# A change to a kernel

A Trainium2 kernel in raw Bass. Each change is traced through the code before it is run; then its result is given, and at the end why.

## The inputs

From the reference program:

~~~python
kernel_name = 'mk_seq_postln_d1_jaxref_r4_cb6094'
_drawn_inputs = setup_inputs
def setup_inputs(seed: int=0):
    np.random.seed(seed)
    _w = jnp.asarray
    def _L0_attn_setup():
        import jax, jax.numpy as jnp
        import numpy as np
        B, T, D = (4, 1024, 256)
        def _rmsnorm(y, w):
            return y * jax.lax.rsqrt(jnp.mean(y * y, axis=-1, keepdims=True) + 1e-06) * w
        key = jax.random.key(seed)
        ks = jax.random.split(key, 6)
        std = np.sqrt(2.0 / D).astype(np.float32)
        return {'x': jax.random.normal(ks[0], (B, T, D), dtype=jnp.float32), 'Wr': jax.random.normal(ks[1], (D, D), dtype=jnp.float32) * std, 'Wk': jax.random.normal(ks[2], (D, D), dtype=jnp.float32) * std, 'Wv': jax.random.normal(ks[3], (D, D), dtype=jnp.float32) * std, 'Wo': jax.random.normal(ks[4], (D, D), dtype=jnp.float32) * std, 'decay': jnp.ones((D,), dtype=jnp.float32) * 0.99, 'ln_w': jnp.ones((D,), dtype=jnp.float32)}
    _L0_attn_in = _L0_attn_setup()
    def _L0_ffn_setup():
        import jax, jax.numpy as jnp
        import numpy as np
        def _binarize(w):
            alpha = jax.lax.stop_gradient(jnp.mean(jnp.abs(w), axis=1, keepdims=True))
            bw = alpha * jnp.sign(w)
            return w + jax.lax.stop_gradient(bw - w)
        key = jax.random.key(seed)
        k1, k2, k3, k4, k5 = jax.random.split(key, 5)
        D, H = (256, 1024)
        x = jax.random.normal(k1, (64, 196, D), dtype=jnp.float32)
        w1 = jax.random.normal(k2, (H, D), dtype=jnp.float32) * 0.02
        b1 = jax.random.normal(k3, (H,), dtype=jnp.float32) * 0.02
        w2 = jax.random.normal(k4, (D, H), dtype=jnp.float32) * 0.02
        b2 = jax.random.normal(k5, (D,), dtype=jnp.float32) * 0.02
        return {'x': x, 'w1': w1, 'b1': b1, 'w2': w2, 'b2': b2}
    _L0_ffn_in = _L0_ffn_setup()
    _d = {'L0_attn_x': _L0_attn_in['x'], 'L0_attn_Wr': _L0_attn_in['Wr'], 'L0_attn_Wk': _L0_attn_in['Wk'], 'L0_attn_Wv': _L0_attn_in['Wv'], 'L0_attn_Wo': _L0_attn_in['Wo'], 'L0_attn_decay': _L0_attn_in['decay'], 'L0_attn_ln_w': _L0_attn_in['ln_w'], 'L0_ffn_w1': _L0_ffn_in['w1'], 'L0_ffn_b1': _L0_ffn_in['b1'], 'L0_ffn_w2': _L0_ffn_in['w2'], 'L0_ffn_b2': _L0_ffn_in['b2']}
    _x0 = _d['L0_attn_x']
    _d['L0_attn_x'] = jax.random.normal(jax.random.fold_in(jax.random.key(seed), 1), (8, 2048, 256), dtype=_x0.dtype)
    del _x0
    return _d
def setup_inputs(seed=0):
    import zlib
    import numpy as np
    out = dict(_drawn_inputs(seed))
    spreads = {'L0_attn_decay': (0.9900000095367432, 0.2), 'L0_attn_ln_w': (1.0, 0.2)}
    factors = {'L0_ffn_b1': 8.0, 'L0_ffn_b2': 2.923}
    for name, (base, spread) in spreads.items():
        noise = np.random.default_rng([zlib.crc32(name.encode()), seed]).standard_normal(out[name].shape)
        drawn = base * np.exp(spread * noise) if base else spread * noise
        out[name] = jnp.asarray(drawn.astype(out[name].dtype))
    for name, factor in factors.items():
        out[name] = (out[name] * factor).astype(out[name].dtype)
    return out
~~~

## The kernel

This version passes the check below. Parts that the changes do not touch are left out, as marked.

~~~python
import concourse.bass as bass
from concourse import mybir
from contextlib import ExitStack
P = 128
def postln_layer_kernel(nc, x, Wr, Wk, Wv, Wo, decay, ln_w, w1, b1, w2, b2, out):
    fp32, fp16, bf16 = mybir.dt.float32, mybir.dt.float16, mybir.dt.bfloat16
    ALU, ACT, AX = mybir.AluOpType, mybir.ActivationFunctionType, mybir.AxisListType
    B, T, D = x.shape
    H = w1.shape[0]
    CH = 512
    CPB = T // CH
    NCH = B * CPB
    TT = CH // P
    DC = D // P
    HC = H // P
    TOP = 16384.0
# ... lines 17 to 20 left out
    TINY = 1e-30
    EPS_RMS, EPS_LN = 1e-6, 1e-5
# ... lines 23 to 25 left out
    out_v = out.rearrange("b (c tt p) d -> (b c) p tt d", c=CPB, p=P)
    ctx = ExitStack()
    with ctx:
        def sb(name, shape, dt=fp32):
            return ctx.enter_context(nc.sbuf_tensor(name, shape, dt))
        def sem(name):
            return ctx.enter_context(nc.semaphore(name))
        ident = sb("ident", [P, P])
        ident16 = sb("ident16", [P, P], fp16)
        ones_col = sb("ones_col", [P, 1])
        ones_sq = sb("ones_sq", [P, P])
        ones_16 = sb("ones_16", [P, P], bf16)
        proj_hi = sb("proj_hi", [P, 3, DC, D], fp16)
        proj_lo = sb("proj_lo", [P, 3, DC, D], fp16)
        wo_hi = sb("wo_hi", [P, DC, D], fp16)
        wo_lo = sb("wo_lo", [P, DC, D], fp16)
        wo_inv = sb("wo_inv", [P, 1])
        w1T = sb("w1T", [P, DC, H], fp16)
# ... lines 44 to 50 stand in the diff
        w_inv = sb("w_inv", [P, 3])
        proj_in = sb("proj_in", [P, 3, DC, D])
        wo_in = sb("wo_in", [P, DC, D])
        w1_in = sb("w1_in", [P, HC, D])
# ... lines 55 to 64 left out
        alpha1 = sb("alpha1", [P, HC])
        alpha2 = sb("alpha2", [P, DC])
# ... lines 67 to 72 stand in the diff
        r_tanh = sb("r_tanh", [P, DC, CH])
        k_sb = sb("k_sb", [P, DC, CH])
        kvg = sb("kvg", [P, DC, CH])
        state = [sb(f"state{n}", [P, DC, CH]) for n in range(2)]
        y = sb("y", [P, DC, CH])
        y_hi = sb("y_hi", [P, DC, CH], fp16)
        y_lo = sb("y_lo", [P, DC, CH], fp16)
        bounds = sb("bounds", [P, DC + 1])
# ... lines 81 to 93 left out
        res = [sb(f"res{n}", [P, TT, D]) for n in range(CPB)]
        x1_st = sb("x1_st", [P, 2, TT, D], fp16)
        x1_t = sb("x1_t", [P, 2, TT, DC, P], fp16)
        x1_hi, x1_lo = x1_t[:, 0], x1_t[:, 1]
# ... lines 98 to 104 stand in the diff
        z_rstd = sb("z_rstd", [P, TT])
        z_neg = sb("z_neg", [P, TT])
        z_shift = sb("z_shift", [P, TT])
        warm = sb("warm", [P, 1])
# ... lines 109 to 114 stand in the diff
        ps_f = ctx.enter_context(nc.psum_tensor("ps_f", [P, 2, CH], fp32))
        ps_r = ctx.enter_context(nc.psum_tensor("ps_r", [P, 3, CH], fp32))
        ps_s = ctx.enter_context(nc.psum_tensor("ps_s", [P, CH], fp32))
        f1_bank = [ps_f[:, 0, :], ps_f[:, 1, :], ps_r[:, 2, :]]
# ... lines 119 to 130 stand in the diff
        s_small_in, s_decay_in = sem("small_in_s"), sem("decay_in_s")
        s_zeroed, s_ident, s_const = sem("zeroed_s"), sem("ident_s"), sem("const_s")
        s_wmax, s_wsum = sem("wmax_s"), sem("wsum_s")
        s_setup_pe, s_setup_ev, s_setup_v, s_setup_a = (sem(n) for n in ("setup_pe", "setup_ev", "setup_v", "setup_a"))
        s_sgn, s_sgn2, s_wcopy, s_ready = sem("sgn_s"), sem("sgn2_s"), sem("wcopy_s"), sem("weights_ready_s")
        s_winv, s_wscl, s_proj_hi, s_alpha = sem("winv_s"), sem("wscl_s"), sem("proj_hi_s"), sem("alpha_s")
        s_clip = sem("clip_s")
# ... lines 138 to 144 stand in the diff
        s_scan, s_y, s_ysq, s_ysqs = sem("scan_s"), sem("y_s"), sem("ysq_s"), sem("ysqs_s")
        s_yq, s_yq2, s_yscl, s_yinv, s_yinv2, s_yh, s_yl = (sem(n) for n in (
            "yq_s", "yq2_s", "yscl_s", "yinv_s", "yinv2_s", "yh_s", "yl_s"))
        s_bounds, s_xbounds = sem("bounds_s"), sem("xbounds_s")
        s_sums, s_root = sem("sums_s"), sem("root_s")
        s_o, s_ms, s_rms, s_u = sem("o_s"), sem("ms_s"), sem("rms_s"), sem("u_s")
        s_ust, s_umv, s_uve, s_urstd = sem("ust_s"), sem("umv_s"), sem("uve_s"), sem("urstd_s")
        s_x1, s_t1, s_x1h, s_x1l, s_x1t = sem("x1_s"), sem("t1_s"), sem("x1h_s"), sem("x1l_s"), sem("x1t_s")
# ... lines 153 to 159 stand in the diff
        def stand_alone(eng):
            eng.sem_inc(s_passed[eng is nc.vector], 1)
        def steps_of(eng, prologue, step):
            prologue()
            with eng.Fori(0, B - 1) as b:
# ... lines 165 to 168 left out
        def flat(t):
            return t.rearrange("p tt dc t -> p tt (dc t)")
        def banks(t):
            return t.rearrange("p a (b d) -> p (a b) d", d=D)
        def tile_groups(left):
            n = HC // 2 if left > 2 else 1
# ... lines 175 to 181 stand in the diff
            def load(c, b, j):
                sp.dma_start(x_in[j][:, :, :], x_v[c]).then_inc(s_x_in[j], 16)
            for n in range(CPB):
                sp.sem_inc(s_stored[n], 16)
            sp.sem_inc(s_zout, TT)
            sp.sem_inc(s_xt, 16)
            sp.sem_inc(s_x1t, 16)
# ... lines 189 to 197 left out
            def transpose(dst, src):
                return sp.dma_start(dst[:, :, :, :, :].rearrange("p s tt dc t -> p (s tt dc) t"),
                                    src[:, :, :, :].rearrange("p s tt d -> p (s tt d)"), transpose=True)
            def step(i, b, j, left):
# ... lines 202 to 204 left out
                if left > 2:
                    sp.wait_ge(s_x1l, i + 2)
                    sp.wait_ge(s_f1, HC * i + HC)
                    sp.sem_inc(s_issued, 1)
                    transpose(x1_t, x1_st).then_inc(s_x1t, 16)
                if left > 3:
                    sp.wait_ge(s_xl, i + 4)
# ... lines 212 to 222 stand in the diff
                for tt in range(TT):
                    for dc in range(DC):
                        last = nc.tensor.transpose(banks(dst)[:, tt, dc * P:(dc + 1) * P],
                                                   src[:, tt, dc * P:(dc + 1) * P], ident[:, :])
# ... lines 227 to 258 left out
            def O(c, k, last_chunk=False):
                dst = o_last if last_chunk else o_tok
                pe.wait_ge(s_ysqs, c + 1)
                for tt in range(TT):
                    last = nc.tensor.matmul(ps_s[:, tt:tt + 1], y_sqs[:, tt * P:(tt + 1) * P], ones_col[:, :],
                                            start=True, stop=True)
                last.then_inc(s_sums, 1)
# ... lines 266 to 272 stand in the diff
                    n = 0
                    for dc in range(DC):
                        for yy, w in ((y_hi, wo_hi), (y_hi, wo_lo), (y_lo, wo_hi)):
# ... lines 276 to 282 stand in the diff
                    pe.wait_ge(s_gelu, HC * c)
                transposes(ps_f[:, :, :], res[j], c).then_inc(s_t1, 1)
            def F1(c, left, tiles=range(HC), moved=False, gates=2):
                if moved:
                    pe.wait_ge(s_x1t, 16 * c + 16)
                pe.wait_ge(s_x1h, c + 1)
                pe.wait_ge(s_x1l, c + 1)
                for hc in tiles:
                    if hc == 0 and moved:
                        pe.wait_ge(s_gelu, HC * c)
                    if hc == NF - 1:
                        pe.wait_ge(s_r, DC * c + DC * min(left, gates))
                    if hc >= NF:
                        pe.wait_ge(s_gelu, HC * c + hc - NF + 1)
                    for dc in range(DC):
                        for n, xx in enumerate((x1_hi, x1_lo)):
                            last = nc.tensor.matmul(f1_bank[hc % NF], w1T[:, dc, hc * P:(hc + 1) * P],
                                                    xx[:, :, dc, :], start=(dc == 0 and n == 0),
# ... lines 301 to 307 stand in the diff
                pe.wait_ge(s_ysq, 2 * c + 2)
                if left > 3:
                    pe.wait_ge(s_xtmp, c + 2)
                nc.tensor.matmul(ps_bounds[:, 0:DC], ones_16[:, :], bounds_16[:, 0:DC], start=True,
                                 stop=True).then_inc(s_bounds, 1)
            def sum_wmax(dst, m, n, maxima):
# ... lines 314 to 343 stand in the diff
                    for ec in range(DC):
                        last = nc.tensor.transpose(proj_bank[n][:, dc * D + ec * P:dc * D + (ec + 1) * P],
                                                   proj_in[:, n, ec, dc * P:(dc + 1) * P], ident[:, :])
                last.then_inc(s_setup_pe, 1)
            def wo_transposes():
                pe.wait_ge(s_wo_in, 16)
                for dc in range(DC):
                    for ec in range(DC):
                        last = nc.tensor.transpose(ps_f[:, 1, dc * D + ec * P:dc * D + (ec + 1) * P],
# ... lines 353 to 374 left out
            def prologue():
# ... lines 376 to 413 left out
                sum_wmax(ps_wmax[:, 5:6], 5, 1, 6)
                F1(0, NCH, range(NF))
# ... lines 416 to 448 stand in the diff
                    F1(i + 1, left - 1, range(2, HC))
            steps_of(pe, prologue, step)
        @block.scalar
        def _(act):
            def xh(c, j, slot=0):
                act.wait_ge(s_tx, c + 1)
                act.wait_ge(s_xscl, c + 1)
                nc.scalar.activation(flat(x_split[slot][0]), banks(x_bank[slot][:, 0:DC, :]), ACT.Copy,
                                     scale=x_scl[:, j, 0:1]).then_inc(s_xh, 1)
# ... lines 458 to 476 left out
            def x1h_rows(c, j):
                act.wait_ge(s_x1, TT * c + TT)
                act.wait_ge(s_x1t, 16 * c)
                nc.scalar.activation(x1_st[:, 0], res[j][:, :, :], ACT.Copy, scale=X1S).then_inc(s_x1h, 1)
            def x1h(c, nth):
                act.wait_ge(s_t1, nth)
                nc.scalar.activation(flat(x1_hi), banks(ps_f[:, :, :]), ACT.Copy, scale=X1S).then_inc(s_x1h, 1)
            def gelu(c, tiles=range(HC)):
                for hc in tiles:
                    act.wait_ge(s_f1, HC * c + hc + 1)
# ... lines 487 to 500 stand in the diff
                act.wait_ge(s_gelu, HC * c + part.stop)
                nc.scalar.activation(hid_hi[:, part, :], hid[:, part, :], ACT.Copy,
                                     scale=hid_scale[:, :]).then_inc(s_hh, part.stop - part.start)
            act.dma_start(dec_c[:, 0, :], decay.rearrange("(c p) -> p c", p=P),
                          allow_slow_non_contiguous=True).then_inc(s_decay_in, 16)
            act.dma_start(lnw_c[:, :], ln_w.rearrange("(c p) -> p c", p=P),
# ... lines 507 to 516 stand in the diff
            for n in range(3):
                act.wait_ge(s_setup_pe, n + 1)
                act.wait_ge(s_wscl, n + 1)
                nc.scalar.activation(proj_hi[:, n].rearrange("p c e -> p (c e)"), proj_bank[n], ACT.Copy,
                                     scale=w_scl[:, n:n + 1]).then_inc(s_proj_hi, 1)
            def clip_table(n):
                cols = slice(n * CH, (n + 1) * CH)
# ... lines 524 to 535 left out
            def alphas1():
                act.wait_ge(s_w1_in, 16)
                for hc in range(HC):
                    nc.scalar.activation(abs_w1[:, hc, :], w1_in[:, hc, :], ACT.Abs,
                                         accum_out=alpha1[:, hc:hc + 1]).then_inc(s_alpha, 1)
            def alphas2():
                act.wait_ge(s_w2_in, 16)
                for dc in range(DC):
                    nc.scalar.activation(abs_w2[:, dc, :], w2_in[:, dc, :], ACT.Abs,
                                         accum_out=alpha2[:, dc:dc + 1]).then_inc(s_alpha, 1)
            def w1_copies():
# ... lines 547 to 552 stand in the diff
                    dst = w2T[:, half * 4:half * 4 + 4, :].rearrange("p a d -> p (a d)")
                    nc.scalar.activation(dst, ps_o[:, half, :].bitcast(fp16), ACT.Copy).then_inc(s_wcopy, 1)
            def prologue():
# ... lines 556 to 561 stand in the diff
                clip_table(1)
                r_gates(0, 0, (1,))
                signs(w1_in, w1_sgn, s_w1_in, s_sgn)
                ysq(0)
                r_gates(1, 1, (0,))
# ... lines 567 to 572 stand in the diff
                ysq(1)
                xh(2, 2)
                alphas2()
                clip_table(2)
                yh(1)
# ... lines 578 to 594 stand in the diff
                if left > 3:
# ... lines 596 to 602 stand in the diff
                    gelu(i + 1, range(0, 3))
# ... lines 604 to 609 stand in the diff
                    if left > 2:
# ... lines 611 to 613 left out
                    for part in tile_groups(left - 1):
                        if part.start > 3 or left == 2:
                            gelu(i + 1, range(part.start, part.stop))
# ... lines 617 to 630 stand in the diff
                                               scalar=x_scl[:, j, 0:1], in1=flat(x_split[slot][0]), op0=ALU.mult,
# ... lines 632 to 638 stand in the diff
                nc.vector.tensor_reduce(y_q[:, 0:1], ps_bounds[:, 0:DC], AX.X, ALU.add).then_inc(s_yq, 1)
                dve.wait_ge(s_yq, c + 1)
                nc.vector.tensor_scalar(y_q[:, 1:2], y_q[:, 0:1], 1.0 / YTOP ** 2, TINY, ALU.mult,
                                        ALU.max).then_inc(s_yq2, 1)
            def kvs(c, j, ec):
                dve.wait_ge(s_xun, c + 1)
# ... lines 645 to 668 left out
            def mean_sq(c):
                dve.wait_ge(s_sums, c + 1)
                nc.vector.tensor_scalar(ms[:, :], ps_s[:, 0:TT], 1.0 / D, 4.0 * EPS_RMS, ALU.mult,
# ... lines 672 to 679 stand in the diff
            def ustats(c):
                for tt in range(TT):
                    dve.wait_ge(s_u, TT * c + tt + 1)
                    nc.vector.bn_stats(u_st[:, tt, :], u[:, tt, :]).then_inc(s_ust, 1)
# ... lines 684 to 706 left out
            def hl(c, part, tail=None):
                if tail is None:
                    dve.wait_ge(s_hh, HC * c + (HC // 2 if part.stop <= HC // 2 else HC))
                elif part.start in POOL_TILES:
                    dve.wait_ge(s_hh_odd, len(POOL_TILES) * tail + POOL_TILES.index(part.start) + 1)
                else:
                    dve.wait_ge(s_hh, HC * (NCH - 2) + len(ACT_TILES) * tail + ACT_TILES.index(part.start) + 1)
# ... lines 714 to 728 stand in the diff
                    nc.vector.bn_aggr(z_mv[:, tt, :], z_st[:, tt, :]).then_inc(s_zmv, 1)
            chain = sem("dve_setup_chain")
# ... lines 731 to 735 left out
            def proj_scale(n):
                nc.vector.tensor_reduce(w_max[:, n:n + 1], proj_in[:, n], AX.XY, ALU.max,
                                        apply_absolute_value=True).then_inc(s_wmax, 1)
# ... lines 739 to 745 stand in the diff
            take_xbound(0, 0)
# ... lines 747 to 784 left out
            def hidden_bound():
# ... lines 786 to 790 left out
                nc.vector.tensor_scalar_mul(f1_scale[:, :], alpha1[:, :], 1.0 / (D * X1S)).then_inc(s_ready, 1)
            def hidden_scale():
                dve.wait_ge(s_wsum, 5)
                link(nc.vector.tensor_scalar_max(w_max[:, 5:6], ps_wmax[:, 5:6], TINY))
                link(nc.vector.reciprocal(w_scl[:, 5:6], w_max[:, 5:6]))
                nc.vector.tensor_scalar_mul(hid_scale[:, :], w_scl[:, 5:6], HTOP).then_inc(s_ready, 1)
# ... lines 797 to 803 stand in the diff
                kvs(0, 0, 0)
# ... lines 805 to 809 left out
                wo_split_lo()
# ... lines 811 to 817 stand in the diff
                mean_sq(0)
# ... lines 819 to 828 left out
                clip_min(3)
# ... lines 830 to 836 stand in the diff
                    residual1(i + 1, (j + 1) % CPB, o_tok if left > 2 else o_last)
                if left > 3:
                    take_xbound(i + 3, (j + 3) % CPB)
# ... lines 840 to 844 left out
                if left > 2:
                    kvs(i + 2, (j + 2) % CPB, 0)
# ... lines 847 to 856 stand in the diff
                elif left > 1:
                    for part in parts[2:5]:
                        hl(i, part, 0)
                    x1l(i + 1)
                    for part in parts[5:]:
# ... lines 862 to 875 stand in the diff
            steps_of(dve, prologue, step)
        @block.gpsimd
# ... lines 878 to 887 stand in the diff
            def y_unscale(c):
                nc.gpsimd.tensor_tensor(y_inv[:, 0:1], y_q[:, 1:2], half_one[:, :], ALU.pow).then_inc(s_yinv, 1)
                pool.wait_ge(s_yinv, c + 1)
                nc.gpsimd.tensor_tensor(y_inv[:, 1:2], y_inv[:, 0:1], wo_inv[:, :], ALU.mult).then_inc(s_yinv2, 1)
# ... lines 892 to 911 left out
            def root_z(c):
                pool.wait_ge(s_zmv, TT * c + TT)
                pool.wait_ge(s_zout, TT * c + TT)
                stand_alone(pool)
                nc.gpsimd.tensor_scalar(z_ve[:, :], z_mv[:, :, 1], EPS_LN, 1.0, ALU.add, ALU.mult).then_inc(s_zve, 1)
                pool.wait_ge(s_zve, c + 1)
                nc.gpsimd.tensor_tensor(z_rstd[:, :], z_ve[:, :], neg_half[:, :], ALU.pow).then_inc(s_zrstd, 1)
                nc.gpsimd.tensor_scalar(z_neg[:, :], z_mv[:, :, 0], -1.0, 1.0, ALU.mult, ALU.mult).then_inc(s_zneg, 1)
# ... lines 920 to 925 stand in the diff
            nc.gpsimd.memset(ones_sq[:, :], 1.0)
            nc.gpsimd.memset(ones_16[:, :], 1.0)
            nc.gpsimd.memset(neg_half[:, :], -0.5)
            nc.gpsimd.memset(neg_one[:, :], -1.0)
# ... lines 930 to 950 left out
            def prologue():
# ... lines 952 to 962 left out
                y_scale(1)
# ... lines 964 to 975 stand in the diff
                if left > 2:
                    ysqs(i + 2)
                if left > 2:
                    root_rms(i + 2)
# ... lines 980 to 986 stand in the diff
_OUTS = [((8, 2048, 256), 'float32')]
# ... lines 988 to 1005 left out
~~~

## The check

Each version is built for the chip and then run in the instruction-level simulator with its race detector on. The run must end, and the outputs must be finite and agree with the reference within bounds. A version can fail by a data race, a semaphore race, a deadlock, NaN or inf, wrong values, a read of memory that it has not written, or a refusal by the build. The simulator fills memory that was never written with NaN and refuses most reads of bytes that still belong to an earlier tile.

## Change 1, to the kernel above

~~~diff
--- before.py
+++ after.py
@@ -44,7 +44,10 @@
         w2T = sb("w2T", [P, HC, D], fp16)
         f1_scale = sb("f1_scale", [P, HC])
         b1c = sb("b1c", [P, HC])
-        b2c = sb("b2c", [P, DC])
+        b2_row = sb("b2_row", [P, TT, D])
+        alpha2_row = sb("alpha2_row", [P, TT // 2, D])
+        diag = sb("diag", [P, DC, P])
+        x_sq = sb("x_sq", [P, TT, D], bf16)
         hid_scale = sb("hid_scale", [P, 1])
         decay_f = sb("decay_f", [P, DC, CH])
         clip_g = sb("clip_g", [P, DC, T])
@@ -67,6 +70,7 @@
         hid_bound = sb("hid_bound", [P, 2, HC])
         x_in = [sb(f"x_in{n}", [P, TT, D]) for n in range(CPB)]
         x_scl = sb("x_scl", [P, CPB, 5])
+        x_root = sb("x_root", [P, 1])
         x_st = sb("x_st", [P, 2, TT, D], fp16)
         x_t = sb("x_t", [P, 2, TT, DC, P], fp16)
         x_hi, x_lo = x_t[:, 0], x_t[:, 1]
@@ -98,7 +102,6 @@
         hid = sb("hid", [P, HC, CH])
         hid_hi = sb("hid_hi", [P, HC, CH], fp16)
         hid_lo = sb("hid_lo", [P, HC, CH], fp16)
-        z_t = sb("z_t", [P, DC, CH])
         z_st = sb("z_st", [P, TT, 6])
         z_mv = sb("z_mv", [P, TT, 2])
         z_ve = sb("z_ve", [P, TT])
@@ -109,6 +112,7 @@
         neg_one = sb("neg_one", [P, 1])
         neg_half = sb("neg_half", [P, TT])
         half_one = sb("half_one", [P, 1])
+        z_t = w1_in[:, 0:TT, :]
         abs_w1 = hid[:, 0:HC // 2, :].rearrange("p a (b d) -> p (a b) d", d=D)
         abs_w2 = hid[:, HC // 2:HC, :].rearrange("p (c a) t -> p c (a t)", c=DC)
         ps_o = ctx.enter_context(nc.psum_tensor("ps_o", [P, 2, CH], fp32))
@@ -119,12 +123,14 @@
         NF = len(f1_bank)
         proj_bank = [ps_o[:, 0, :], ps_o[:, 1, :], ps_f[:, 0, :]]
         o_tok = ps_o[:, :, :].rearrange("p a (b d) -> p (a b) d", d=D)
+        z_bank = [t[:, n, 0:D] for t in (ps_o, ps_r) for n in range(2)]
         o_last = ps_r[:, 0:2, :].rearrange("p a (b d) -> p (a b) d", d=D)
         x_bank, x_split = [ps_r, ps_o], [(x_hi, x_lo), (x1_hi, x1_lo)]
         ps_bounds = ps_s[:, TT:TT + DC + 1]
         bounds_16 = bounds[:, :].bitcast(bf16)[:, 1::2]
         ps_wmax = ps_s[:, TT + DC + 1:TT + DC + 7]
         ps_womax = ps_f[:, 0, 0:2]
+        ps_arow = ps_s[:, CH - D:CH]
         w_max_16 = w_max[:, :].bitcast(bf16)[:, 1::2]
         s_proj_in = [sem(f"proj_in_s{n}") for n in range(3)]
         s_wo_in, s_w1_in, s_w2_in = (sem(n) for n in ("wo_in_s", "w1_in_s", "w2_in_s"))
@@ -138,7 +144,7 @@
         s_lnw, s_wo_hi = sem("lnw_s"), sem("wo_hi_s")
         s_passed = [sem("passed_pool_s"), sem("passed_dve_s")]
         s_x_in = [sem(f"x_in_s{n}") for n in range(CPB)]
-        s_xmax, s_xscl, s_xun = sem("xmax_s"), sem("xscl_s"), sem("xun_s")
+        s_xscl, s_xun = sem("xscl_s"), sem("xun_s")
         s_xtmp = sem("xtmp_s")
         s_tx, s_xh, s_xl, s_xt = sem("tx_s"), sem("xh_s"), sem("xl_s"), sem("xt_s")
         s_proj, s_r, s_kg, s_kvg = sem("proj_s"), sem("r_s"), sem("kg_s"), sem("kvg_s")
@@ -153,7 +159,9 @@
         s_hh_odd = sem("hh_odd_s")
         s_issued = sem("issued_s")
         s_f1, s_gelu, s_hh, s_hl = sem("f1_s"), sem("gelu_s"), sem("hh_s"), sem("hl_s")
-        s_f2, s_zt, s_t2, s_zadd = sem("f2_s"), sem("zt_s"), sem("t2_s"), sem("zadd_s")
+        s_f2, s_zmul, s_x1b, s_zadd = sem("f2_s"), sem("zmul_s"), sem("x1b_s"), sem("zadd_s")
+        s_diag, s_arow = sem("diag_s"), sem("arow_s")
+        s_xsq, s_xroot = sem("xsq_s"), sem("xroot_s")
         s_zst, s_zmv, s_zve, s_zrstd, s_zout = sem("zst_s"), sem("zmv_s"), sem("zve_s"), sem("zrstd_s"), sem("zout_s")
         s_zneg, s_zshift = sem("zneg_s"), sem("zshift_s")
         s_stored = [sem(f"stored_s{n}") for n in range(CPB)]
@@ -175,7 +183,7 @@
             return [slice(h, h + n) for h in range(0, HC, n)]
         POOL_TILES = [1, 3]
         ACT_TILES = [h for h in range(HC) if h not in POOL_TILES]
-        quarter = [slice(0, HC // 4), slice(HC // 4, HC // 2)]
+        pairs = [slice(h, h + 2) for h in range(0, HC, 2)]
         block = ctx.enter_context(nc.Block())
         @block.sync
         def _(sp):
@@ -212,11 +220,16 @@
                     sp.wait_ge(s_proj, 6 * i + 18)
                     sp.sem_inc(s_issued, 1)
                     transpose(x_t, x_st).then_inc(s_xt, 16)
-                sp.wait_ge(s_zout, TT * i + 2 * TT)
-                sp.dma_start(out_v[i], res[j][:, :, :]).then_inc(s_stored[j], 16)
+                if left > 1:
+                    sp.wait_ge(s_zout, TT * i + 2 * TT)
+                    sp.dma_start(out_v[i], res[j][:, :, :]).then_inc(s_stored[j], 16)
+                else:
+                    for half in (slice(0, 2), slice(2, TT)):
+                        sp.wait_ge(s_zout, TT * i + TT + half.stop)
+                        sp.dma_start(out_v[i][:, half], res[j][:, half, :]).then_inc(s_stored[j], 16)
             steps_of(sp, lambda: None, step)
             for n in range(CPB):
-                sp.wait_ge(s_stored[n], 16 + 16 * B)
+                sp.wait_ge(s_stored[n], 16 + 16 * B + (16 if n == CPB - 1 else 0))
         @block.tensor
         def _(pe):
             def transposes(dst, src, c):
@@ -266,7 +279,7 @@
                 pe.wait_ge(s_yh, c + 1)
                 pe.wait_ge(s_yl, c + 1)
                 if k >= 2 and not last_chunk:
-                    pe.wait_ge(s_zadd, c - 1)
+                    pe.wait_ge(s_zmul, 2 * c - 2)
                 elif k == 1:
                     pe.wait_ge(s_wcopy, 4)
                 for tt in range(TT):
@@ -276,7 +289,8 @@
                             last = nc.tensor.matmul(dst[:, tt, :], yy[:, dc, tt * P:(tt + 1) * P], w[:, dc, :],
                                                     start=(n == 0), stop=(n == 3 * DC - 1))
                             n += 1
-                last.then_inc(s_o, 1)
+                    if tt % 2:
+                        last.then_inc(s_o, 1)
             def T1(c, j, first):
                 pe.wait_ge(s_x1, TT * c + TT)
                 if not first:
@@ -301,7 +315,7 @@
                                                     stop=(dc == DC - 1 and n == 1))
                     last.then_inc(s_f1, 1)
             def sum_xbound(c):
-                pe.wait_ge(s_xmax, c + 1)
+                pe.wait_ge(s_xsq, c + 1)
                 nc.tensor.matmul(ps_bounds[:, DC:DC + 1], ones_16[:, :], bounds_16[:, DC:DC + 1], start=True,
                                  stop=True).then_inc(s_xbounds, 1)
             def sum_bounds(c, left):
@@ -314,30 +328,40 @@
                 pe.wait_ge(s_wmax, maxima)
                 nc.tensor.matmul(dst, ones_16[:, :], w_max_16[:, m:m + n], start=True,
                                  stop=True).then_inc(s_wsum, 1)
-            def F2(c, left, groups):
-                if groups[0].start == 0:
+            def F2(c, left, pieces):
+                if 0 in pieces[0][0] and pieces[0][1].start == 0:
                     if left > 2:
                         pe.wait_ge(s_u, TT * c + 2 * TT)
                     else:
-                        pe.wait_ge(s_zadd, c)
-                for tiles in groups:
-                    for dc in range(DC):
-                        for hc in tiles:
-                            if dc == 0:
-                                pe.wait_ge(s_hl, HC * c + hc + 1)
-                            for n, hh in enumerate((hid_hi, hid_lo)):
-                                last = nc.tensor.matmul(ps_o[:, dc, :], w2T[:, hc, dc * P:(dc + 1) * P],
-                                                        hh[:, hc, :], start=(hc == 0 and n == 0),
-                                                        stop=(hc == HC - 1 and n == 1))
+                        pe.wait_ge(s_zmul, 2 * c)
+                for tiles, hcs in pieces:
+                    for hc in hcs[::2]:
+                        if tiles[0] == 0:
+                            pe.wait_ge(s_hl, HC * c + hc + 2)
+                        for tt in tiles:
+                            for h in (hc, hc + 1):
+                                for n, hh in enumerate((hid_hi, hid_lo)):
+                                    last = nc.tensor.matmul(o_tok[:, tt, :], hh[:, h, tt * P:(tt + 1) * P],
+                                                            w2T[:, h, :], start=(h == 0 and n == 0),
+                                                            stop=(h == HC - 1 and n == 1))
+                    if tiles[-1] % 2:
+                        last.then_inc(s_f2, 1)
+            def F2_last(c):
+                pe.wait_ge(s_zmul, 2 * c)
+                for hc in range(HC):
+                    pe.wait_ge(s_hl, HC * c + hc + 1)
+                    for tt in range(TT):
+                        for n, hh in enumerate((hid_hi, hid_lo)):
+                            last = nc.tensor.matmul(z_bank[tt], hh[:, hc, tt * P:(tt + 1) * P], w2T[:, hc, :],
+                                                    start=(hc == 0 and n == 0), stop=(hc == HC - 1 and n == 1))
                         if hc == HC - 1:
                             last.then_inc(s_f2, 1)
-            def T2(c):
-                pe.wait_ge(s_zt, DC * c + DC)
-                for tt in range(TT):
-                    for dc in range(DC):
-                        last = nc.tensor.transpose(o_tok[:, tt, dc * P:(dc + 1) * P],
-                                                   z_t[:, dc, tt * P:(tt + 1) * P], ident[:, :])
-                last.then_inc(s_t2, 1)
+            def alpha2_to_row():
+                pe.wait_ge(s_diag, 1)
+                for dc in range(DC):
+                    last = nc.tensor.matmul(ps_arow[:, dc * P:(dc + 1) * P], ones_sq[:, :], diag[:, dc, :],
+                                            start=True, stop=True)
+                last.then_inc(s_arow, 1)
             def proj_transposes(n):
                 pe.wait_ge(s_proj_in[n], 16)
                 for dc in range(DC):
@@ -416,33 +440,34 @@
                 pe.wait_ge(s_ready, 2)
                 sum_xbound(3)
                 F1(0, NCH, range(NF, HC))
+                pe.wait_ge(s_xtmp, 4)
+                alpha2_to_row()
                 pe.wait_ge(s_gelu, 6)
                 R(2, False, looped=False, ecs=(0,), ms=(2,))
                 R(2, False, looped=False, ecs=(1,))
             def step(i, b, j, left):
-                if left > 2:
-                    F2(i, left, (range(0, HC // 2), range(HC // 2, HC)))
+                odd = [((1,), range(0, HC)), ((3,), range(0, HC))]
+                if left > 2:
+                    F2(i, left, [((0, 2), range(0, HC))] + odd)
+                elif left > 1:
+                    F2(i, left, [((0, 2), range(0, 2))])
+                    T1(i + 1, (j + 1) % CPB, False)
+                    F2(i, left, [((0, 2), range(2, HC))] + odd)
                 else:
-                    F2(i, left, (range(0, 1), range(1, 2)))
-                if left == 2:
-                    T1(i + 1, (j + 1) % CPB, False)
-                if left < 3:
-                    F2(i, left, [range(h, h + 2) for h in range(2, HC, 2)])
+                    F2_last(i)
                 if left > 1:
                     F1(i + 1, left - 1, range(0, 2), left > 2)
-                T2(i)
-                if left > 2:
+                if left > 2:
+                    F1(i + 1, left - 1, range(2, 3), True)
                     pe.wait_ge(s_ms, i + 2)
                     sum_bounds(i + 2, left)
-                    F1(i + 1, left - 1, range(2, 3), True)
                     mid = HC - 2 if left > 3 else HC // 2 + 1
                     F1(i + 1, left - 1, range(3, mid), True)
                     O(i + 2, 2, last_chunk=left == 3)
-                    F1(i + 1, left - 1, range(mid, HC - 1), True)
+                    F1(i + 1, left - 1, range(mid, HC), True)
                     if left > 4:
                         pe.wait_ge(s_ms, i + 3)
                         sum_xbound(i + 4)
-                    F1(i + 1, left - 1, range(HC - 1, HC), True)
                     if left > 3:
                         R(i + 3, False)
                 elif left > 1:
@@ -487,14 +512,17 @@
                     nc.scalar.activation(hid[:, hc, :], f1_bank[hc % NF], ACT.Gelu,
                                          bias=b1c[:, hc:hc + 1],
                                          scale=f1_scale[:, hc:hc + 1]).then_inc(s_gelu, 1)
-            def zt(c):
-                for dc in range(DC):
-                    act.wait_ge(s_f2, DC * c + dc + 1)
-                    nc.scalar.activation(z_t[:, dc, :], ps_o[:, dc, :], ACT.Identity, bias=b2c[:, dc:dc + 1],
-                                         scale=alpha2[:, dc:dc + 1]).then_inc(s_zt, 1)
-            def norm2(c, j):
+            def xsq(c, b, j, first=False):
+                act.wait_ge(s_x_in[j], 16 * b + 16)
+                if not first:
+                    act.wait_ge(s_xbounds, c)
+                nc.scalar.activation(x_sq[:, :, :], x_in[j][:, :, :], ACT.Square,
+                                     accum_out=bounds[:, DC:DC + 1]).then_inc(s_xsq, 1)
+            def norm2(c, j, last=False):
                 act.wait_ge(s_zshift, c + 1)
                 for tt in range(TT):
+                    if last and tt == 2:
+                        act.wait_ge(s_zshift, c + 2)
                     nc.scalar.activation(res[j][:, tt, :], res[j][:, tt, :], ACT.Identity,
                                          bias=z_shift[:, tt:tt + 1], scale=z_rstd[:, tt:tt + 1]).then_inc(s_zout, 1)
             def hh(c, part):
@@ -507,10 +535,11 @@
                           allow_slow_non_contiguous=True).then_inc(s_small_in, 16)
             act.dma_start(b1c[:, :], b1.rearrange("(c p) -> p c", p=P),
                           allow_slow_non_contiguous=True).then_inc(s_small_in, 16)
-            act.dma_start(b2c[:, :], b2.rearrange("(c p) -> p c", p=P),
-                          allow_slow_non_contiguous=True).then_inc(s_small_in, 16)
+            act.dma_start(b2_row[:, :, :], b2.rearrange("(o n d) -> o n d", o=1, n=1).to_broadcast(
+                [P, TT, D])).then_inc(s_small_in, 16)
             act.wait_ge(s_decay_in, 16)
             nc.scalar.activation(dec_c[:, 1, :], dec_c[:, 0, :], ACT.Sigmoid).then_inc(s_setup_a, 1)
+            xsq(0, 0, 0, first=True)
             act.wait_ge(s_setup_v, 1)
             nc.scalar.activation(dec_c[:, 2, :], dec_c[:, 1, :], ACT.Ln).then_inc(s_setup_a, 1)
             xh(0, 0)
@@ -547,6 +576,10 @@
                 act.wait_ge(s_setup_pe, 5)
                 for dc in range(DC):
                     nc.scalar.activation(w1T[:, dc, :], ps_f[:, dc, :].bitcast(fp16), ACT.Copy).then_inc(s_wcopy, 1)
+            def take_alpha2_row():
+                act.wait_ge(s_arow, 1)
+                for n in range(TT // 2):
+                    nc.scalar.activation(alpha2_row[:, n, :], ps_arow, ACT.Copy)
             def w2_copies():
                 act.wait_ge(s_setup_pe, 6)
                 for half in range(2):
@@ -556,6 +589,7 @@
                 act.wait_ge(s_setup_a, 2)
                 act.wait_ge(s_const, 1)
                 clip_table(0)
+                xsq(1, 0, 1)
                 r_gates(0, 0, (0,))
                 wo_split_hi()
                 xh(1, 1, slot=1)
@@ -567,6 +601,7 @@
                 yh(0)
                 w1_copies()
                 r_gates(1, 1, (1,))
+                xsq(2, 0, 2)
                 alphas1()
                 signs(w2_in, w2_sgn, s_w2_in, s_sgn2)
                 act.wait_ge(s_ysqs, 1)
@@ -578,17 +613,18 @@
                 clip_table(3)
                 w2_copies()
                 x1h(0, 1)
+                xsq(3, 0, 3)
                 nc.scalar.activation(warm[:, :], ones_col[:, :], ACT.Gelu)
                 act.wait_ge(s_ready, 1)
                 gelu(0)
+                take_alpha2_row()
                 act.wait_ge(s_ready, 2)
                 hh(0, tile_groups(NCH)[0])
-                act.wait_ge(s_alpha, HC + DC + 1)
             def step(i, b, j, left):
                 if left > 2:
                     r_gates(i + 2, (j + 2) % CPB, (0,))
+                    hh(i, tile_groups(left)[1])
                     x1h_rows(i + 1, (j + 1) % CPB)
-                    hh(i, tile_groups(left)[1])
                     r_gates(i + 2, (j + 2) % CPB, (1,))
                 elif left > 1:
                     x1h(i + 1, 2)
@@ -596,7 +632,6 @@
                     xh_rows(i + 3, (j + 3) % CPB)
                 if left > 2:
                     ysq(i + 2, (0,))
-                zt(i)
                 if left > 2:
                     ysq(i + 2, (1,))
                 if left > 3:
@@ -604,6 +639,8 @@
                     yh(i + 2)
                     gelu(i + 1, range(3, HC - 2))
                     hh(i + 1, tile_groups(left - 1)[0])
+                    if left > 4:
+                        xsq(i + 4, b + 1, j)
                     gelu(i + 1, range(HC - 2, HC))
                     norm2(i, j)
                 elif left > 1:
@@ -617,14 +654,10 @@
                         if part.start in ACT_TILES:
                             hh(i + 1, part)
                 if left < 4:
-                    norm2(i, j)
+                    norm2(i, j, left == 1)
             steps_of(act, prologue, step)
         @block.vector
         def _(dve):
-            def xmax(c, b, j):
-                dve.wait_ge(s_x_in[j], 16 * b + 16)
-                nc.vector.tensor_reduce(bounds[:, DC:DC + 1], x_in[j][:, :, :], AX.XY, ALU.max,
-                                        apply_absolute_value=True).then_inc(s_xmax, 1)
             def xl(c, j, slot=0):
                 dve.wait_ge(s_xh, c + 1)
                 nc.vector.scalar_tensor_tensor(out=flat(x_split[slot][1]), in0=banks(x_bank[slot][:, 0:DC, :]),
@@ -632,7 +665,7 @@
                                                op1=ALU.subtract).then_inc(s_xl, 1)
             def take_xbound(c, j):
                 dve.wait_ge(s_xbounds, c + 1)
-                nc.vector.tensor_scalar(x_scl[:, j, 1:2], ps_bounds[:, DC:DC + 1], TINY, 1.0 / TOP, ALU.max,
+                nc.vector.tensor_scalar(x_scl[:, j, 1:2], ps_bounds[:, DC:DC + 1], TINY, 1.0 / TOP ** 2, ALU.max,
                                         ALU.mult).then_inc(s_xtmp, 1)
             def take_bounds(c):
                 dve.wait_ge(s_bounds, c + 1)
@@ -672,8 +705,9 @@
                                         ALU.add).then_inc(s_ms, 1)
             def residual1(c, j, src=o_tok):
                 dve.wait_ge(s_rms, c + 1)
-                dve.wait_ge(s_o, c + 1)
                 for tt in range(TT):
+                    if tt % 2 == 0:
+                        dve.wait_ge(s_o, 2 * c + tt // 2 + 1)
                     nc.vector.scalar_tensor_tensor(out=u[:, tt, :], in0=src[:, tt, :], scalar=rms[:, tt:tt + 1],
                                                    in1=x_in[j][:, tt, :], op0=ALU.mult,
                                                    op1=ALU.add).then_inc(s_u, 1)
@@ -714,15 +748,38 @@
                 nc.vector.scalar_tensor_tensor(out=hid_lo[:, part, :], in0=hid[:, part, :], scalar=hid_scale[:, :],
                                                in1=hid_hi[:, part, :], op0=ALU.mult,
                                                op1=ALU.subtract).then_inc(s_hl, part.stop - part.start)
+            def zmul(c):
+                for half in range(2):
+                    dve.wait_ge(s_f2, 2 * c + half + 1)
+                    nc.vector.tensor_tensor(z_t[:, 2 * half:2 * half + 2, :], o_tok[:, 2 * half:2 * half + 2, :],
+                                            alpha2_row[:, :, :], ALU.mult).then_inc(s_zmul, 1)
             def zadd(c, j):
-                dve.wait_ge(s_t2, c + 1)
-                nc.vector.tensor_tensor(res[j][:, :, :], o_tok[:, :, :], res[j][:, :, :], ALU.add).then_inc(s_zadd, 1)
-            def zstats(c, j, between=None):
+                dve.wait_ge(s_zmul, 2 * c + 2)
+                dve.wait_ge(s_x1b, 16 * c + 16)
+                nc.vector.tensor_tensor(res[j][:, :, :], z_t[:, :, :], res[j][:, :, :], ALU.add).then_inc(s_zadd, 1)
+            def diagonal():
+                dve.wait_ge(s_alpha, HC + DC + 1)
+                for dc in range(DC):
+                    last = nc.vector.tensor_scalar(diag[:, dc, :], ident[:, :], alpha2[:, dc:dc + 1], None, ALU.mult)
+                last.then_inc(s_diag, 1)
+            def z_last(c, j):
+                dve.wait_ge(s_x1b, 16 * c + 16)
+                for tt in range(TT):
+                    dve.wait_ge(s_f2, 2 * c + tt + 1)
+                    nc.vector.tensor_tensor(z_t[:, tt, :], z_bank[tt], alpha2_row[:, 0, :], ALU.mult).then_inc(s_zmul, 1)
+                    dve.wait_ge(s_zmul, 2 * c + tt + 1)
+                    nc.vector.tensor_tensor(res[j][:, tt, :], z_t[:, tt, :], res[j][:, tt, :], ALU.add).then_inc(s_zadd, 1)
+                    dve.wait_ge(s_zadd, c + tt + 1)
+                    nc.vector.bn_stats(z_st[:, tt, :], res[j][:, tt, :]).then_inc(s_zst, 1)
+                    if tt % 2:
+                        dve.wait_ge(s_zst, TT * c + tt + 1)
+                        stand_alone(dve)
+                        for t in (tt - 1, tt):
+                            nc.vector.bn_aggr(z_mv[:, t, :], z_st[:, t, :]).then_inc(s_zmv, 1)
+            def zstats(c, j):
                 dve.wait_ge(s_zadd, c + 1)
                 for tt in range(TT):
                     nc.vector.bn_stats(z_st[:, tt, :], res[j][:, tt, :]).then_inc(s_zst, 1)
-                if between is not None:
-                    mean_sq(between)
                 dve.wait_ge(s_zst, TT * c + TT)
                 stand_alone(dve)
                 for tt in range(TT):
@@ -739,7 +796,6 @@
                 dve.wait_ge(s_wsum, n + 1)
                 link(nc.vector.tensor_scalar(w_inv[:, n:n + 1], ps_wmax[:, n:n + 1], TINY, 1.0 / TOP, ALU.max, ALU.mult))
                 nc.vector.reciprocal(w_scl[:, n:n + 1], w_inv[:, n:n + 1]).then_inc(s_wscl, 1)
-            xmax(0, 0, 0)
             dve.wait_ge(s_decay_in, 16)
             dve.wait_ge(s_setup_a, 1)
             nc.vector.tensor_scalar_max(dec_c[:, 1, :], dec_c[:, 1, :], CLIP_DEC).then_inc(s_setup_v, 1)
@@ -797,7 +853,6 @@
                 nc.vector.tensor_scalar(alpha2[:, :], alpha2[:, :], w_max[:, 5:6], 1.0 / (H * HTOP), ALU.mult,
                                         ALU.mult).then_inc(s_alpha, 1)
             def prologue():
-                xmax(1, 0, 1)
                 wo_maxima()
                 take_xbound(1, 1)
                 dve.wait_ge(s_clip, DC)
@@ -811,7 +866,6 @@
                 take_bounds(0)
                 dve.wait_ge(s_clip, 2 * DC)
                 kvs(1, 1, 0)
-                xmax(2, 0, 2)
                 yl(0)
                 scans(1, 1, 0)
                 kvs(1, 1, 1)
@@ -830,7 +884,7 @@
                 x1l(0)
                 mean_sq(1)
                 hidden_scale()
-                xmax(3, 0, 3)
+                diagonal()
             def step(i, b, j, left):
                 parts = tile_groups(left)
                 if left > 1:
@@ -847,10 +901,9 @@
                 if left > 1:
                     norm1(i + 1, b + (j + 1) // CPB, (j + 1) % CPB)
                 if left > 2:
-                    for part in quarter:
+                    for part in pairs:
                         hl(i, part)
                     x1l_rows(i + 1, (j + 1) % CPB)
-                    hl(i, parts[1])
                     scans(i + 2, (j + 2) % CPB, 0)
                     kvs(i + 2, (j + 2) % CPB, 1)
                     scans(i + 2, (j + 2) % CPB, 1)
@@ -862,14 +915,17 @@
                         hl(i, part, 0)
                 if left > 3:
                     xl_rows(i + 3, (j + 3) % CPB)
+                if left > 1:
+                    zmul(i)
                 if left > 2:
                     take_bounds(i + 2)
-                zadd(i, j)
-                if left > 2:
                     yl(i + 2)
-                zstats(i, j, i + 2 if left > 2 else None)
-                if left > 4:
-                    xmax(i + 4, b + 1, j)
+                    mean_sq(i + 2)
+                if left > 1:
+                    zadd(i, j)
+                    zstats(i, j)
+                else:
+                    z_last(i, j)
                 if left == 2:
                     for part in tile_groups(left - 1):
                         hl(i + 1, part, 1)
@@ -878,10 +934,18 @@
         def _(pool):
             def scales(c, j):
                 pool.wait_ge(s_xtmp, c + 1)
-                nc.gpsimd.tensor_tensor(x_scl[:, j, 0:1], x_scl[:, j, 1:2], neg_one[:, :], ALU.pow).then_inc(s_xscl, 1)
+                nc.gpsimd.tensor_tensor(x_scl[:, j, 0:1], x_scl[:, j, 1:2], neg_half[:, 0:1], ALU.pow).then_inc(s_xscl, 1)
             def unscales(c, j):
+                pool.wait_ge(s_xscl, c + 1)
+                nc.gpsimd.tensor_tensor(x_root[:, :], x_scl[:, j, 0:1], x_scl[:, j, 1:2], ALU.mult).then_inc(s_xroot, 1)
+                pool.wait_ge(s_xroot, c + 1)
                 nc.gpsimd.tensor_tensor(x_scl[:, j, 2:5], w_inv[:, :],
-                                        x_scl[:, j, 1:2].to_broadcast([P, 3]), ALU.mult).then_inc(s_xun, 1)
+                                        x_root[:, :].to_broadcast([P, 3]), ALU.mult).then_inc(s_xun, 1)
+            def x1b(c, j, moved):
+                if moved:
+                    pool.wait_ge(s_x1t, 16 * c + 16)
+                pool.wait_ge(s_x1l, c + 1)
+                pool.dma_start(res[j][:, :, :], b2_row[:, :, :], accum_op=ALU.add).then_inc(s_x1b, 16)
             def y_scale(c):
                 pool.wait_ge(s_yq2, c + 1)
                 nc.gpsimd.tensor_tensor(y_scl[:, :], y_q[:, 1:2], neg_half[:, 0:1], ALU.pow).then_inc(s_yscl, 1)
@@ -920,6 +984,21 @@
                 pool.wait_ge(s_zrstd, c + 1)
                 pool.wait_ge(s_zneg, c + 1)
                 nc.gpsimd.tensor_tensor(z_shift[:, :], z_neg[:, :], z_rstd[:, :], ALU.mult).then_inc(s_zshift, 1)
+            def root_z_half(c, half):
+                cols = slice(2 * half, 2 * half + 2)
+                pool.wait_ge(s_zmv, TT * c + 2 * half + 2)
+                pool.wait_ge(s_zout, TT * c + TT)
+                stand_alone(pool)
+                nc.gpsimd.tensor_scalar(z_ve[:, cols], z_mv[:, cols, 1], EPS_LN, 1.0, ALU.add,
+                                        ALU.mult).then_inc(s_zve, 1)
+                pool.wait_ge(s_zve, c + half + 1)
+                nc.gpsimd.tensor_tensor(z_rstd[:, cols], z_ve[:, cols], neg_half[:, cols], ALU.pow).then_inc(s_zrstd, 1)
+                nc.gpsimd.tensor_scalar(z_neg[:, cols], z_mv[:, cols, 0], -1.0, 1.0, ALU.mult,
+                                        ALU.mult).then_inc(s_zneg, 1)
+                pool.wait_ge(s_zrstd, c + half + 1)
+                pool.wait_ge(s_zneg, c + half + 1)
+                nc.gpsimd.tensor_tensor(z_shift[:, cols], z_neg[:, cols], z_rstd[:, cols],
+                                        ALU.mult).then_inc(s_zshift, 1)
             nc.gpsimd.memset(ident[:, :], 0.0).then_inc(s_zeroed, 1)
             nc.gpsimd.memset(ident16[:, :], 0.0).then_inc(s_zeroed, 1)
             nc.gpsimd.memset(ones_col[:, :], 1.0)
@@ -964,12 +1043,14 @@
                 y_unscale(1)
                 ysqs(1)
                 root_rms(1)
+                x1b(0, 0, False)
             def step(i, b, j, left):
                 if left > 3:
                     scales(i + 3, (j + 3) % CPB)
                     unscales(i + 3, (j + 3) % CPB)
                 if left > 1:
                     root_u(i + 1)
+                    x1b(i + 1, (j + 1) % CPB, left > 2)
                 if left > 2:
                     y_scale(i + 2)
                     y_unscale(i + 2)
@@ -980,7 +1061,11 @@
                 if left in (2, 3):
                     for h in POOL_TILES:
                         hh_odd(i + 1, slice(h, h + 1))
-                root_z(i)
+                if left > 1:
+                    root_z(i)
+                else:
+                    for half in range(2):
+                        root_z_half(i, half)
             steps_of(pool, prologue, step)
 _INS = ['L0_attn_x', 'L0_attn_Wr', 'L0_attn_Wk', 'L0_attn_Wv', 'L0_attn_Wo', 'L0_attn_decay', 'L0_attn_ln_w',
         'L0_ffn_w1', 'L0_ffn_b1', 'L0_ffn_w2', 'L0_ffn_b2']
~~~

### Trace

1. The diff in order.
- SBUF: `b2c` goes; `b2_row`, `alpha2_row`, `diag`, `x_sq`, `x_root` come; `z_t` becomes a view of `w1_in`.
- PSUM views: `z_bank` (ps_o and ps_r banks 0, 1), and `ps_arow` (ps_s columns 256:512).
- Semaphores: `s_xmax`, `s_zt`, `s_t2` go; `s_zmul`, `s_x1b`, `s_diag`, `s_arow`, `s_xsq`, `s_xroot` come.
- SP: the last store is split in two halves.
- PE: `s_o` rises twice per chunk; F2 writes token-major; `F2_last` and `alpha2_to_row` are new; T2 goes.
- ACT: `xsq` and `take_alpha2_row` are new; `zt` goes; `norm2` gains a second wait.
- DVE: `xmax` goes; `zmul`, `diagonal`, `z_last` are new; `mean_sq` moves.
- Pool: square-root scaling, accumulating DMA `x1b`, and `root_z_half`.

2. Sizes: CPB = 4, NCH = 32, TT = 4, DC = 2, HC = 8. The new tiles take 4096 + 2048 + 1024 + 2048 + 4 bytes, less `z_t` 4096 and `b2c` 8, so growth is 5116 bytes. The total cannot be formed from the printed lines.

3. Does the new scale overflow fp16? `xsq` gives row sums of squares, and PE sums them over partitions. `1.0 / TOP ** 2` followed by pow -0.5 gives TOP / sqrt(sum). For normal data the sum is near 131072, so the scale is near 45. Any |x| is at most sqrt(sum), up to bf16 truncation, so the product stays near or below 16384. `x_root` = m^-0.5 * m = sqrt(m), the correct inverse. Its waits on `s_xscl` and `s_xroot` close the Pool reads after writes.

4. `xsq` rewrites `bounds[:, DC]`. `act.wait_ge(s_xbounds, c)` follows PE's previous read. In step i, `xsq(i+4)` follows gelu tiles 3..5. F1 tile 7 needs `s_gelu` 8c+5, already supplied, so PE reaches `sum_xbound(i+4)`. No cycle there.

5. `alpha2_to_row` waits for `s_diag`. `s_alpha` reaches 8 + 2 + 1 = 11 = `HC + DC + 1`, so `diagonal` runs. `s_xtmp` 4 comes from `take_xbound(3)` in DVE step 0, behind residual1(1). That needs `s_o` 3 and 4 from O(1); `s_ready` 2 follows mean_sq(1), so O(1) has begun on PE already. Does ACT's `ps_arow` read collide with a later PE write to ps_s? ACT reads it before `hh(0, ...)`, whose completion gates `s_hl` and hence F2(0), ahead of sum_bounds(2). The same chain orders `alpha2_row` before `zmul(0)`.

6. F2 in steps 0..30: tiles 0 and 2 interleave in different banks, then tile 1, then tile 3. The start of tile 1 clears bits of bank 0, but tile 0 is already finished. The PSUM page says data is not cleared. Only tiles 1 and 3 raise `s_f2`, to 2c+1 and 2c+2, matching `zmul`. DVE reads bank 0 while PE writes bank 1. O(i+2) waits for `s_zmul` 2(i+2)-2 = 2i+2. At left == 2, `F2` waits for 2c. The second call starts at hc 2 and does not set start again.

7. `F2_last(31)` waits for `s_zmul` 62, from 31 zmuls of two each. The previous ps_r data was read by residual1(31), earlier on DVE. Each tile has its own bank, and four increments take `s_f2` to 63..66, matching `2 * c + tt + 1`. `s_zadd` begins at 31 and matches `c + tt + 1`. `s_zshift` 32 and 33 match norm2's two waits. The `s_stored[3]` total is 16 + 128 + 16, matching the final wait.

8. Removed waits around `z_mv`. Formerly zt(c) followed norm2(c-1) on ACT, so zadd(c) followed root_z(c-1). For c up to 30 a replacement exists: `root_u(c+1)` follows root_z(c-1) on Pool, and norm1(c+1) needs it before zstats(c). For c = 31 there is no root_u. DVE's hl(31) needs `hh_odd(31)` and hh(31), both ahead of root_z(30) and norm2(30). `x1b(31)` is also ahead of root_z(30). No printed wait puts `bn_aggr(z_mv)` of chunk 31 after Pool's z_mv reads for chunk 30. That is a possible write-after-read race at the very end, though far apart in expected time.

9. Does `x1b` block Pool for ever? In step i it waits for `s_x1t` 16(i+1)+16. The transpose needs x1l_rows(i+1) on DVE and F1(i). DVE gets there using root_u(i+1), which is ahead of x1b on Pool, and kvs(i+2), whose unscale was issued in the step before. Lines 202 to 204 of SP's step are left out; the printed lines show no cycle.

10. Does `x1b` harm readers of res? It waits for `s_x1l` c+1, after x1h and x1l have read the residual. `zadd` waits for `s_x1b` before reading res. The operands are SBUF to SBUF and the accumulate is issued from GpSimd, as the Trainium skill's DMA page requires. The visible part does not show which engine waits for `s_small_in`, so the order of `b2_row`'s load stays undecided.

11. Can one wait on `s_x1b` be met by different increments? Every DMA does `.then_inc(s_x1b, 16)` on one semaphore. Pool issues x1b(0) at the prologue's end. In step 0 Pool issues x1b(1) after `s_x1t` 32 and `s_x1l` 2. Neither implies that x1b(0) has landed. The only printed wait on `s_x1b` before the last chunk is in zadd. DVE step 0 runs x1l_rows(1), which releases x1b(1), before `zadd(0)` waits for 16. Both DMAs may be in flight at that wait.

12. Is one issuing queue enough to order them? The Trainium skill's DMA page says two DMAs are not ordered by queue, and that two in flight on one semaphore can fill a threshold with each other's engine increments. The threshold 16 can be met by parts of x1b(0) and x1b(1). Every middle step repeats it: x1b(i+1) is released before zadd(i) has waited for `16 * i + 16`. By contrast `s_stored[n]` and `s_x_in[n]` are kept per slot. The two final stores do share `s_stored[3]`, but their wait asks for the full sum, so either order meets it correctly.

13. Ranking: the shared `s_x1b` is structural from step 0 on, and is met before the possible z_mv race at chunk 31. Arithmetic and bank use close. The forecast is a semaphore race on `s_x1b` at `zadd`; the doubt is whether long real gaps between the DMAs keep the detector quiet.

Verdict before the run: it fails with a semaphore race (chance of passing: 35 in 100).

### Result

The version failed with a semaphore race.

~~~text
SemaphoreRace: DVE (I-3149) waits for semaphore $181 x1b_s >= 16, which can be met by Pool (I-3920) (incremented it to 16) and also by Pool (I-3955) (incremented it to 32): on hardware the wait may pass after either.
~~~

## Trying a fix

Steps 11 and 12: the `x1b_s >= 16` is `zadd(0)`'s; I-3920 is x1b(0), I-3955 x1b(1). A Pool wait for chunk i before x1b(i+1) orders the increments. Step 8's unordered z_mv overwrite needs chunk 30's `s_zshift` before `z_last`.

~~~diff
--- before.py
+++ after.py
@@ -764,4 +764,5 @@
                 last.then_inc(s_diag, 1)
             def z_last(c, j):
+                dve.wait_ge(s_zshift, c)
                 dve.wait_ge(s_x1b, 16 * c + 16)
                 for tt in range(TT):
@@ -1051,4 +1052,5 @@
                 if left > 1:
                     root_u(i + 1)
+                    pool.wait_ge(s_x1b, 16 * i + 16)
                     x1b(i + 1, (j + 1) % CPB, left > 2)
                 if left > 2:
~~~

Each accumulate now follows the full landing of the one before, so a later increment is ordered after those that zadd counts. The awaited DMA is already issued, so no cycle arises. `s_zshift` 31 comes from root_z(30), whose inputs precede z_last on DVE, and it follows both z_mv reads. The main risk is a wait in a left-out line that rests on an old count, such as that of `s_o`, or an unseen order for the load of `b2_row`. Chance of passing: 70 in 100.

The patched version passed the check.

The run confirms that with both waits the race on `s_x1b` is gone and nothing else shows; the patched version was not run on a chip. The Pool wait cures the fault. It gives up any overlap of two bias accumulates, and holds Pool's later work in the step until chunk i's has landed. The `z_mv` wait was not tested alone, so its need rests on the trace. It stands at the head of `z_last`, earlier than it must: only `bn_aggr` there overwrites `z_mv`, so a wait just before the first one would do. The forecast rightly left the load of `b2_row` open.

## Why change 1 failed

The Trainium skill's DMA page gives the deciding rule: two DMAs in flight on one semaphore can fill a threshold with each other's engine increments. When a `>=` wait counts a DMA, an uncounted increment is safe only when it is ordered after the wait or after the increments that the wait counted, and here it was neither. Before the change no DMA stood here: `zt` added the bias on ACT, and `T2` and `s_t2` carried the result to `zadd`.

By that page a chip can be harmed. `zadd` could pass early and read `res` without the bias, and the accumulate's late write could overwrite what `zadd` stored. Not run.

The trace in hindsight. The forecast was right. Steps 11 and 12 decided it, and they hold. Recounted: 5116 bytes of growth, `s_alpha` 11, `s_f2` 63 to 66, `s_zmul` 62, all as stated.

Step 8's possible race on `z_mv` at chunk 31 also stands in the failing code. Before the change, `zt(31)` came after norm2(30) on ACT and so put zadd(31) after root_z(30). In the patched version `dve.wait_ge(s_zshift, c)` waits for 31, which root_z(30) supplies after its last read of `z_mv`. No run shows that race.

Step 9 (no deadlock) and step 10 (the wait for `b2_row`) rested partly on left-out lines. The patched version adds one wait on Pool, for the previous DMA's count, keeps the waits inside `x1b`, and leaves the load of `b2_row` unaltered; the check objects to neither matter there.

To carry over. When a change adds a repeated DMA that counts on one semaphore, check every wait on that semaphore. Each increment that the wait does not count must be ordered after the wait, or after the increments that it counts. Waiting for the previous DMA's full count before each issue does this, and so does issuing the next DMA only after the consumer's wait. DMAs that can be in flight together need separate semaphores, unless the only waits that they can affect ask for their full sum, as the final wait on `s_stored[3]` does. Waits on the engines that free its buffers do not by themselves show that the earlier DMA has landed; they do when the awaited signal follows a wait for it.
